# A change to a kernel

A Trainium2 kernel in raw Bass. Each change is traced through the code before it is run; then its result is given, and at the end why.

## The inputs

From the reference program:

~~~python
kernel_name = 'mk_xattn_ffn_d1_seqx_r4_1ac5d1'
~~~

The reference program's inputs, by name, type and shape:

~~~text
x: float32 [8, 256, 512]
ctx_2048: float32 [8, 256, 512]
_lenS2: int32 [8]
L0_xattn_w_q: float32 [512, 512]
L0_xattn_b_q: float32 [512]
L0_xattn_w_k: float32 [512, 512]
L0_xattn_b_k: float32 [512]
L0_xattn_w_v: float32 [512, 512]
L0_xattn_b_v: float32 [512]
L0_xattn_w_k_img: float32 [512, 512]
L0_xattn_b_k_img: float32 [512]
L0_xattn_w_v_img: float32 [512, 512]
L0_xattn_b_v_img: float32 [512]
L0_xattn_w_o: float32 [512, 512]
L0_xattn_b_o: float32 [512]
L0_xattn_g_q: float32 [512]
L0_xattn_g_k: float32 [512]
L0_xattn_g_k_img: float32 [512]
L0_ffn_router_weight: float32 [8, 512]
L0_ffn_router_bias: float32 [8]
L0_ffn_gate_up_proj: float32 [8, 512, 1024]
L0_ffn_gate_up_proj_bias: float32 [8, 1024]
L0_ffn_down_proj: float32 [8, 512, 512]
L0_ffn_down_proj_bias: float32 [8, 512]
~~~

## The kernel

This version passes the check below. Parts that the changes do not touch are left out, as marked.

~~~python
from contextlib import ExitStack
import numpy as np
import concourse.bass as bass
from concourse import mybir
F32 = mybir.dt.float32
F32R = mybir.dt.float32r
BF16 = mybir.dt.bfloat16
U32 = mybir.dt.uint32
I32 = mybir.dt.int32
ALU = mybir.AluOpType
ACT = mybir.ActivationFunctionType
AX = mybir.AxisListType.X
B = 8
S = 256
D = 512
NH = 16
HD = 32
C = 4
NE = 8
T = 2048
LN_EPS = 1e-5
RMS_EPS = 1e-6
SCALE = 1.0 / float(np.sqrt(np.float32(HD)))
ALPHA = 1.702
LIMIT = 7.0
NT = 23
ER = 2048
RW = 520
SKIP = 4096
TR = NE * ER // 128
GW = 2048
DW = 2056
def program(nc, x, ctxT, wqkvo, bias, bd3, rwT, wga, wgb, wd, cst, cm, out):
    qs = [nc.dram_tensor(f"qs{b}", (2, HD, NH * S), F32, kind="Internal").ap() for b in range(B)]
    ks = [nc.dram_tensor(f"ks{b}", (2, HD, NH * S), F32, kind="Internal").ap() for b in range(B)]
    vs = [nc.dram_tensor(f"vs{b}", (128, 2 * D), F32, kind="Internal").ap() for b in range(B)]
    hb = nc.dram_tensor("hb", (T, RW), F32, kind="Internal").ap()
    slot = nc.dram_tensor("slot", ((TR + 1) * 128, 1), F32, kind="Internal").ap()
    with ExitStack() as top:
        queues = {n: [] for n in ("tensor", "vector", "scalar", "gpsimd", "sync")}
        done = {n: top.enter_context(nc.semaphore(f"done_{n}")) for n in ("tensor", "vector", "scalar", "gpsimd")}
        count = {n: 0 for n in done}
        dsem = {}
        dcount = {}
        def op(eng, fn, *waits):
            count[eng] += 1
            queues[eng].append((fn, [w for w in waits if w is not None], done[eng], 1))
            return (done[eng], count[eng])
        def pe(fn, *waits):
            return op("tensor", fn, *waits)
        def dve(fn, *waits):
            return op("vector", fn, *waits)
        def act(fn, *waits):
            return op("scalar", fn, *waits)
        def pool(fn, *waits):
            return op("gpsimd", fn, *waits)
        def dma(eng, key, fn, *waits):
            if key not in dsem:
                dsem[key] = top.enter_context(nc.semaphore(f"d_{key}"))
                dcount[key] = 0
            dcount[key] += 16
            queues[eng].append((fn, [w for w in waits if w is not None], dsem[key], 16))
            return (dsem[key], dcount[key])
        def load(key, dst, src, *waits, eng="sync"):
            return dma(eng, key, lambda e: e.dma_start(dst, src), *waits)
        def sb(ctx, name, shape, dt=F32, side=None):
            return ctx.enter_context(nc.sbuf_tensor(name, shape, dt, side=side))
        bank = [top.enter_context(nc.psum_tensor(f"bank{i}", [128, 512], F32)) for i in range(8)]
# ... lines 69 to 86 left out
        IOTA = cmt[:, 0:32].rearrange("p (t j e) -> p t j e", t=2, j=2)
        IO8 = cmt[:, 0:8]
        EBASE = cmt[:, 32:40]
        RB = cmt[:, 40:56]
        PIDX = cmt[:, 56:57]
        MH = cmt[0:24, 57:58]
        ML = cmt[0:24, 58:59]
        TI8 = cmt[:, 136:136 + 8 * NT].rearrange("p (i e) -> p i e", e=8)
        IT8 = cmt[:, 320:320 + 8 * NT].rearrange("p (i e) -> p i e", e=8)
        TOK = cmt[:, 504:520]
        SPT = cmt[:, 60:61]
        SPR = cmt[:, 61:62]
        skips = sb(top, "skips", [128, TR + 1])
        t_skip = pool(lambda e: e.memset(skips[:], float(SKIP)))
        t_slot = load("slot", slot.rearrange("(p n) o -> p (n o)", p=128), skips[:], t_skip)
        t_run = dve(lambda e: e.tensor_copy(run[:], EBASE), t_cm)
        agenda = {}
        now = [0]
        def after(n, fn):
            agenda.setdefault(now[0] + n, []).append(fn)
        def step_on():
            now[0] += 1
            todo = agenda.setdefault(now[0], [])
            while todo:
                todo.pop(0)()
            del agenda[now[0]]
        def mm3(o, lh, ll, rh, rl):
            def emit(e):
                n = len(lh)
                last = None
                for c in range(n):
                    for j, (a, b) in enumerate(((lh[c], rh[c]), (lh[c], rl[c]), (ll[c], rh[c]))):
                        last = nc.tensor.matmul(o, a, b, start=(c == 0 and j == 0), stop=(c == n - 1 and j == 2))
                return last
            return emit
        def transposes(o, src, n, np_=128, w=128):
            def emit(e):
                for k in range(n):
                    last = nc.tensor.transpose(o[:, k * np_:(k + 1) * np_], src[:, k * w:(k + 1) * w],
                                               ident[0:np_, 0:np_])
                return last
            return emit
        def split_psum(hi, lo, src, ready, *waits):
            th = act(lambda e: e.activation(hi, src, ACT.Copy), ready, *waits)
            tl = dve(lambda e: e.tensor_tensor(lo, src, hi.bitcast(F32), ALU.subtract), th)
            return th, tl
        v_out = [None] * B
        q_out = [None] * B
        k_out = [None] * B
        wo_ctx = ExitStack()
        whi3 = sb(wo_ctx, "wohi", [128, C * D], F32R)
        wlo3 = sb(wo_ctx, "wolo", [128, C * D], F32R)
        bo = sb(wo_ctx, "bo", [128, D])
        bdh = sb(wo_ctx, "bdh", [24, D], F32R)
        bds = sb(wo_ctx, "bds", [24, D], F32R)
        qst = [sb(wo_ctx, "qst0", [128, NH, S], F32R)]
        early = ExitStack()
        wraw = [sb(early, f"wraw{i}", [128, C * D], side="right") for i in range(2)]
        bdr = sb(early, "bdr", [24, D], side="right")
        bdl = sb(early, "bdl", [24, D], side="right")
        mx = [sb(wo_ctx, f"mx{i}", [128, 2, NH]) for i in range(2)]
        st_in = {}
        st_free = [None] * 3
        v_in = {}
        vb = []
        v_free = []
        def load_values(b):
            v_in[b] = load(f"vb{b % 3}", vb[b % 3][:], vs[b], v_out[b], *st_free[b % 3], *v_free)
        def load_stacks(b, pace):
            i = b % 3
            w = list(st_free[i])
            def part(dst, src, tok, quad, plane):
                st_in[b] = load(f"st{i}", dst[i][32 * quad:32 * quad + 32, :, :].bitcast(F32)
                                .rearrange("p h n -> p (h n)"), src[b][plane], tok[b], *w)
            parts = [lambda q=q, p=p: part(qst, qs, q_out, q, p) for q, p in enumerate((0, 0, 1))] + \
                    [lambda q=q, p=p: part(kst, ks, k_out, q, p) for q, p in enumerate((0, 1, 0))]
            if b:
                parts.append(lambda: load_values(b))
            for n, fn in enumerate(parts):
                if pace:
                    after(pace * n + 1, fn)
                else:
                    fn()
        mx_t = {}
        mx_free = [[], []]
        def head(b, cb, h4):
            return h4 * 4 + cb
        def score_max(b, n, k=None):
            cb, h4 = divmod(n, 4)
            s_ = head(b, cb, h4)
            i = b % 3
            if k is None:
                k = (0, 1, 5)[(NH * b + n) % 3]
            def emit(e):
                for t in range(2):
                    last = nc.tensor.matmul(bank[k][:, t * 256:(t + 1) * 256],
                                            qst[i][0:96, s_, t * 128:(t + 1) * 128], kst[i][0:96, s_, :],
                                            start=True, stop=True)
                return last
            g = pe(emit, st_in[b], *free[k])
            def reduce():
                d_ = dve(lambda e: e.tensor_reduce(mx[b % 2][:, :, n], bank[k][:].rearrange("p (t n) -> p t n", t=2),
                                                   AX, ALU.max), g, *mx_free[b % 2])
                free[k] = [d_]
                mx_t[(b, n // 8)] = d_
            free[k] = None
            after(1, reduce)
        with ExitStack() as ctx:
            WH = [sb(ctx, f"wh{i}", [128, C * D], F32R) for i in range(3)] + [whi3]
            WL = [sb(ctx, f"wl{i}", [128, C * D], F32R) for i in range(3)] + [wlo3]
            bi = [sb(ctx, f"bi{i}", [128, D]) for i in range(5)]
            xt = [sb(ctx, f"xt{i}", [128, 2, D]) for i in range(2)]
            st6 = sb(ctx, "st6", [128, 2, 6])
            mv = sb(ctx, "mv", [128, 2, 2])
            ve = sb(ctx, "ve", [128, 2])
            rs = sb(ctx, "rs", [128, 2])
            hn = [sb(ctx, f"hn{i}", [128, D]) for i in range(2)]
            hth = [qst[0][:, 0:4, :], sb(ctx, "hth1", [128, C, S], F32R)]
            htl = [qst[0][:, 4:8, :], sb(ctx, "htl1", [128, C, S], F32R)]
            cr = [sb(ctx, f"cr{i}", [128, C * S]) for i in range(2)]
            cth = [qst[0][:, 8:12, :].rearrange("p c n -> p (c n)"), sb(ctx, "cth1", [128, C * S], F32R)]
            ctl = [qst[0][:, 12:16, :].rearrange("p c n -> p (c n)"), sb(ctx, "ctl1", [128, C * S], F32R)]
            pf = [sb(ctx, f"pf{i}", [128, D]) for i in range(4)]
            sqj = sb(ctx, "sqj", [128, D])
            ss = [sb(ctx, f"ss{i}", [128, 1]) for i in range(4)]
            sr = [sb(ctx, f"sr{i}", [128, 1]) for i in range(4)]
            qth = [sb(ctx, f"qth{i}", [128, C, S], F32R) for i in range(2)]
            qtl = [sb(ctx, f"qtl{i}", [128, C, S], F32R) for i in range(2)]
            vt = [sb(ctx, f"vt{i}", [128, 2 * D]) for i in range(2)]
            x_in = {}
            x_free = [None, None]
            c_in = {}
# ... lines 219 to 222 left out
            def load_batch(b):
                p = b % 2
                x_in[b] = load(f"x{p}", xt[p][:], x[b * S:(b + 1) * S, :].rearrange("(t p) d -> p t d", p=128), x_free[p])
                c_in[b] = load(f"c{p}", cr[p][:], ctxT[b], *c_free[p])
            load_batch(0)
            b_in = None
            w_t = {}
            def load_w(i, p, *waits):
                return load(f"w{p}", wraw[p][:], wqkvo[i], *waits)
            def split_w(i, p, ready):
                th = act(lambda e: e.activation(WH[i][:], wraw[p][:], ACT.Copy), ready)
                tl = dve(lambda e: e.tensor_tensor(WL[i][:], wraw[p][:], WH[i][:].bitcast(F32), ALU.subtract), th)
                w_t[i] = (th, tl)
                return tl
            w0 = load_w(0, 0)
            w1 = load_w(1, 1)
            for i, dst in enumerate(bi):
                b_in = load("bi", dst[:], bias[i])
            b_in = load("bi", bo[:], bias[5])
            t_bd = load("bd", bdr[:], bd3)
            load_batch(1)
# ... lines 244 to 246 left out
            def mbank():
                ring["m"] += 1
                return (ring["m"] - 1) % 4
            def tbank():
                ring["t"] += 1
                return 4 + (ring["t"] - 1) % 4
            def layer_norm(b):
                p = b % 2
                for t in range(2):
                    s_ = dve(lambda e, t=t: e.bn_stats(st6[:, t, :], xt[p][:, t, :]), x_in[b], ln_free[0])
                for t in range(2):
                    a_ = dve(lambda e, t=t: e.bn_aggr(mv[:, t, :], st6[:, t, :]), s_)
                v_ = dve(lambda e: e.tensor_scalar(ve[:], mv[:, :, 1], LN_EPS, None, ALU.add), a_)
                ln_r[0] = pool(lambda e: e.tensor_tensor(rs[:], ve[:], half[:], ALU.pow), v_, t_half)
            def ln_scale(b):
                p = b % 2
                for t in range(2):
                    n_ = dve(lambda e, t=t: e.tensor_scalar(hn[t][:], xt[p][:, t, :], mv[:, t, 0:1], rs[:, t:t + 1],
                                                            ALU.subtract, ALU.mult), ln_r[0], hn_free[t])
                    ln_t[(b, t)] = n_
                ln_free[0] = n_
                x_free[p] = n_
# ... lines 269 to 271 left out
            def ln_transposes(b):
                p = b % 2
                turned = []
                for t in range(2):
                    k = tbank()
                    g = pe(transposes(bank[k], hn[t], 4), ln_t[(b, t)], t_id, *free[k])
                    hn_free[t] = g
                    turned.append((k, g))
                def evacuate():
                    for t, (k, g) in enumerate(turned):
                        src = bank[k][:].rearrange("p (c n) -> p c n", c=4)
                        th, tl = split_psum(hth[p][:, :, t * 128:(t + 1) * 128], htl[p][:, :, t * 128:(t + 1) * 128],
                                            src, g, ht_free[p])
                        free[k] = [th, tl]
                    ht_t[b] = (th, tl)
# ... lines 287 to 289 left out
            def ctx_split(b):
                p = b % 2
                th = act(lambda e: e.activation(cth[p][:], cr[p][:], ACT.Copy), c_in[b], ct_free[p])
                tl = dve(lambda e: e.tensor_tensor(ctl[p][:], cr[p][:], cth[p][:].bitcast(F32), ALU.subtract), th)
                ct_t[b] = (th, tl)
                c_free[p] = [th, tl]
# ... lines 296 to 304 left out
            def bd_split():
                th = act(lambda e: e.activation(bdh[:], bdr[:], ACT.Copy), t_bd)
                tl = dve(lambda e: e.tensor_tensor(bdl[:], bdr[:], bdh[:].bitcast(F32), ALU.subtract), th)
                tm = dve(lambda e: e.tensor_scalar(bdl[:], bdl[:], ML, None, ALU.mult), tl, t_cm)
                return dve(lambda e: e.scalar_tensor_tensor(out=bds[:], in0=bdh[:].bitcast(F32), scalar=MH, in1=bdl[:],
                                                            op0=ALU.mult, op1=ALU.add), tm)
# ... lines 311 to 314 left out
            def project(b, kind, t):
                nonlocal units
                p = b % 2
                k = mbank()
                if kind == 0:
                    lh = [hth[p][:, c, t * 128:(t + 1) * 128] for c in range(C)]
                    ll = [htl[p][:, c, t * 128:(t + 1) * 128] for c in range(C)]
                    ready = ht_t[b]
                else:
                    lh = [cth[p][:, c * S + t * 128:c * S + (t + 1) * 128] for c in range(C)]
                    ll = [ctl[p][:, c * S + t * 128:c * S + (t + 1) * 128] for c in range(C)]
                    ready = ct_t[b]
                rh = [WH[kind][:, c * D:(c + 1) * D] for c in range(C)]
                rl = [WL[kind][:, c * D:(c + 1) * D] for c in range(C)]
                g = pe(mm3(bank[k][:], lh, ll, rh, rl), *ready, *w_t[kind], *free[k])
                if t == 1 and kind == 0:
                    ht_free[p] = g
                if t == 1 and kind == 2:
                    ct_free[p] = g
                if kind == 2:
                    def bias_v():
                        a = dve(lambda e: e.tensor_tensor(vt[p][:, t * D:(t + 1) * D], bank[k][:], bi[2][:], ALU.add),
                                g, b_in, vt_free[p])
                        free[k] = [a]
                        if t == 1:
                            vt_free[p] = v_out[b] = load(f"v{p}", vs[b], vt[p][:], a)
                    after(1, bias_v)
                    return
                u = units % 4
                units += 1
                def bias():
                    a = dve(lambda e: e.tensor_tensor(pf[u][:], bank[k][:], bi[kind][:], ALU.add), g, b_in, pf_free[u])
                    free[k] = [a]
                    s_ = act(lambda e: e.activation(sqj[:], pf[u][:], ACT.Square, accum_out=ss[u][:]), a)
                    def root():
                        m_ = dve(lambda e: e.tensor_scalar(ss[u][:], ss[u][:], 1.0 / D, RMS_EPS, ALU.mult, ALU.add), s_)
                        r_ = pool(lambda e: e.tensor_tensor(sr[u][:], ss[u][:], half[:, 0:1], ALU.pow), m_, t_half)
                        after(1, lambda: normalise(b, kind, t, u, r_))
                    after(1, root)
                after(1, bias)
            def normalise(b, kind, t, u, r_):
                n_ = dve(lambda e: e.scalar_tensor_tensor(out=pf[u][:], in0=pf[u][:], scalar=sr[u][:, 0:1],
                                                          in1=bi[3 + kind][:], op0=ALU.mult, op1=ALU.mult), r_)
                after(1, lambda: to_heads(b, kind, t, u, n_))
            def to_heads(b, kind, t, u, n_):
                k = tbank()
                g = pe(transposes(bank[k], pf[u], 4), n_, *free[k])
                pf_free[u] = g
                src = bank[k][:].rearrange("p (c n) -> p c n", c=4)
                def evacuate():
                    th, tl = split_psum(qth[kind][:, :, t * 128:(t + 1) * 128], qtl[kind][:, :, t * 128:(t + 1) * 128],
                                        src, g, qt_free[kind])
                    free[k] = [th, tl]
                    if t == 1:
                        store_heads(b, kind, th, tl)
                after(1, evacuate)
            def store_heads(b, kind, th, tl):
                dst = (qs if kind == 0 else ks)[b]
                for n, (tile, tok) in enumerate(((qth[kind], th), (qtl[kind], tl))):
                    for h4 in range(4):
                        o = dst[n].rearrange("d (h m) -> d h m", h=4)[:, h4, :]
                        i = tile[32 * h4:32 * h4 + 32, :, :].bitcast(F32).rearrange("p c n -> p (c n)")
                        z = load(f"s{kind}", o, i, tok)
                qt_free[kind] = z
                (q_out if kind == 0 else k_out)[b] = z
            one_t = []
            for b in range(B):
                for n, (kind, t) in enumerate(((0, 0), (1, 0), (2, 0), (0, 1), (1, 1), (2, 1))):
                    step_on()
                    if b == B - 1 and n == 0:
                        st_free[0] = [ht_free[0], ct_free[0], *w_t[2], *w_t[3], t_bds]
                        load_stacks(0, 0)
                        one_t.append(dve(lambda e: e.memset(kst[0][96:97, :, :].bitcast(F32), 1.0), *st_free[0]))
                    project(b, kind, t)
                    if b == B - 1 and n >= 3:
                        score_max(0, n - 3, tbank())
                    if b + 1 < B:
                        if n == 0 and b > 0:
                            load_batch(b + 1)
                        elif n == 1:
                            layer_norm(b + 1)
                        elif n == 2:
                            ln_scale(b + 1)
                            ctx_split(b + 1)
                        elif n == 3:
                            after(1, ln_transposes(b + 1))
                    if b == 0 and n == 4:
                        split_w(3, 1, w3)
                        t_bds = bd_split()
                        early.close()
                        kst = [sb(wo_ctx, "kst0", [128, NH, S], F32R, side="right")]
            for n in range(6):
                step_on()
                score_max(0, n + 3, tbank())
            step_on()
            over_a = [(done[n], count[n]) for n in ("tensor", "vector", "scalar", "gpsimd")] + \
                     [(dsem[k], dcount[k]) for k in ("s0", "s1", "v0", "v1")]
        with ExitStack() as ctx:
            qst += [sb(ctx, f"qst{i}", [128, NH, S], F32R) for i in (1, 2)]
            kst += [sb(ctx, f"kst{i}", [128, NH, S], F32R) for i in (1, 2)]
            vb += [sb(ctx, f"vb{i}", [128, 2 * D]) for i in range(3)]
            nm = [sb(ctx, f"nm{i}", [8, 2, 128]) for i in range(2)]
            pt = [sb(ctx, f"pt{i}", [128, 512]) for i in range(6)]
            rec = [sb(ctx, f"rec{i}", [128, S]) for i in range(1)]
            of = [sb(ctx, f"of{i}", [128, S]) for i in range(2)]
            oh_ = [sb(ctx, f"oh{i}", [128, C, S], F32R) for i in range(2)]
            ol_ = [sb(ctx, f"ol{i}", [128, C, S], F32R) for i in range(2)]
            xb = [sb(ctx, f"xb{i}", [128, D]) for i in range(4)]
            hr = [sb(ctx, f"hr{i}", [128, RW]) for i in range(2)]
            h2t = [sb(ctx, f"h2t{i}", [128, 512]) for i in range(2)]
            st6B = sb(ctx, "st6b", [128, 6])
            mvB = [sb(ctx, f"mvb{i}", [128, 2]) for i in range(2)]
            veB = [sb(ctx, f"veb{i}", [128, 1]) for i in range(2)]
            rsB = [sb(ctx, f"rsb{i}", [128, 1]) for i in range(2)]
            nmB = [sb(ctx, f"nmb{i}", [128, 1]) for i in range(2)]
            nm_free = [None, None]
            lg = sb(ctx, "lg", [128, 2, NE])
            m8 = sb(ctx, "m8", [128, 2, 8])
            ix = sb(ctx, "ix", [128, 2, 8], U32)
            ixf = sb(ctx, "ixf", [128, 2, 8])
            oht = sb(ctx, "oht", [128, 2, 2, NE])
            dd = sb(ctx, "dd", [128, 2])
            ee = sb(ctx, "ee", [128, 2])
            se = sb(ctx, "se", [128, 2])
            wa = sb(ctx, "wa", [128, 2])
            wb = sb(ctx, "wb", [128, 2])
            tmp8 = sb(ctx, "tmp8", [128, 2, NE])
            M = sb(ctx, "M", [128, 2, NE], BF16)
            pos = sb(ctx, "pos", [128, 2, NE])
            pr = sb(ctx, "pr", [128, 2, 2, NE])
            sl = sb(ctx, "sl", [128, 4])
            si = [sb(ctx, f"si{i}", [128, 4], U32) for i in range(2)]
            sc3 = sb(ctx, "sc3", [128, 2, 3, NE])
            s3t = sb(ctx, "s3t", [24, 256], F32R)
            ob = [sb(ctx, f"ob{i}", [128, D]) for i in range(2)]
            m_in = {}
            v_free += over_a
            st_free[1] = st_free[2] = over_a
            for i in range(1, 3):
                one_t.append(dve(lambda e, i=i: e.memset(kst[i][96:97, :, :].bitcast(F32), 1.0), *over_a))
            def send_max(b, half_):
                k = 6
                def emit(e):
                    for t in range(2):
                        last = nc.tensor.transpose(bank[k][0:8, t * 128:(t + 1) * 128],
                                                   mx[b % 2][:, t, 8 * half_:8 * half_ + 8], ident[:])
                    return last
                g = pe(emit, mx_t[(b, half_)], *free[k])
                if half_:
                    mx_free[b % 2] = [g]
                a_ = act(lambda e: e.activation(nm[half_][:].rearrange("h t n -> h (t n)"), bank[k][0:8, 0:256],
                                                ACT.Copy, scale=-1.0), g, m_in.get((b - 1, half_)), *(over_a if b == 0 else ()))
                free[k] = [a_]
                row = qst[b % 3][96:97, :, :].bitcast(F32).rearrange("p (h c) n -> p c h n", c=4)
                for j in range(2):
                    m_in[(b, half_)] = load(f"m{half_}", row[:, 2 * half_ + j, :, :],
                                            nm[half_][4 * j:4 * j + 4, :, :].rearrange("h t n -> h (t n)"), a_)
            pt_free = [None] * 6
            pt_t = {}
            pn = [0]
            def probs(b, n):
                cb, h4 = divmod(n, 4)
                s_ = head(b, cb, h4)
                i = b % 3
                k = 2 + n % 2
                u = pn[0] % 6
                pn[0] += 1
                def emit(e):
                    for t in range(2):
                        last = nc.tensor.matmul(bank[k][:, t * 256:(t + 1) * 256],
                                                kst[i][0:97, s_, t * 128:(t + 1) * 128], qst[i][0:97, s_, :],
                                                start=True, stop=True)
                    return last
                g = pe(emit, st_in[b], m_in[(b, n // 8)], one_t[b % 3], *free[k])
                a_ = act(lambda e: e.activation(pt[u][:], bank[k][:], ACT.Exp, scale=SCALE), g, pt_free[u])
                free[k] = [a_]
                pt_t[(b, n)] = (u, a_)
                return g
            o_t = {}
            of_free = [None, None]
            o_free = [None, None]
            gn = [0]
            def values(b, g4):
                k = 4
                f = gn[0] % 2
                gn[0] += 1
                us = [pt_t[(b, 4 * g4 + j)] for j in range(4)]
                def emit(e):
                    for half_ in range(2):
                        for t in range(2):
                            for j in range(4):
                                lhs = onef[:] if half_ else vb[b % 3][:, t * D + g4 * 128 + 32 * j:t * D + g4 * 128 + 32 * j + 32]
                                last = nc.tensor.matmul(bank[k][32 * j:32 * j + 32, half_ * 256:half_ * 256 + 256], lhs,
                                                        pt[us[j][0]][:, t * 256:(t + 1) * 256],
                                                        start=(t == 0), stop=(t == 1))
                    return last
                g = pe(emit, *[u[1] for u in us], v_in[b], t_onef, *free[k])
                for u in us:
                    pt_free[u[0]] = g
                free[k] = None
                rs_ = []
                def invert(a):
                    rs_.append(dve(lambda e: e.reciprocal(rec[0][:, a:a + 128], bank[k][:, 256 + a:384 + a]), g))
                def divide():
                    m_ = dve(lambda e: e.tensor_tensor(of[f][:], bank[k][:, 0:256], rec[0][:], ALU.mult), rs_[1], of_free[f])
                    free[k] = [m_]
                    h_ = act(lambda e: e.activation(oh_[b % 2][:, g4, :], of[f][:], ACT.Copy), m_, o_free[b % 2])
                    l_ = pool(lambda e: e.tensor_tensor(ol_[b % 2][:, g4, :], of[f][:], oh_[b % 2][:, g4, :].bitcast(F32),
                                                        ALU.subtract), h_, o_free[b % 2])
                    of_free[f] = l_
                    o_t[b] = (h_, l_)
                after(1, lambda: invert(0))
                after(2, lambda: invert(128))
                after(3, divide)
                return g
            xb_free = [None] * 4
            xb_in = {}
            hr_free = [None, None]
            x2_t = {}
            h2_t = {}
            ob_free = [None, None]
            base_out = []
            lg_t = {}
            def load_x(b):
                for t in range(2):
                    u = 2 * (b % 2) + t
                    z = load(f"xb{u}", xb[u][:], x[b * S + t * 128:b * S + (t + 1) * 128, :], xb_free[u],
                             *(over_a if b < 2 else ()))
                    def add_bo(t=t, u=u, z=z):
                        xb_in[(b, t)] = pool(lambda e: e.tensor_tensor(xb[u][:], xb[u][:], bo[:], ALU.add), z, b_in)
                    if b < 2:
                        add_bo()
                    else:
                        after(6, add_bo)
            def out_project(b, t):
                k = 6 + t
                lh = [oh_[b % 2][:, c, t * 128:(t + 1) * 128] for c in range(C)]
                ll = [ol_[b % 2][:, c, t * 128:(t + 1) * 128] for c in range(C)]
                rh = [whi3[:, c * D:(c + 1) * D] for c in range(C)]
                rl = [wlo3[:, c * D:(c + 1) * D] for c in range(C)]
                g = pe(mm3(bank[k][:], lh, ll, rh, rl), *o_t[b], *w_t[3], *free[k])
                if t == 1:
                    o_free[b % 2] = g
                free[k] = None
                u = 2 * (b % 2) + t
                def residual():
                    a_ = dve(lambda e: e.tensor_tensor(xb[u][:], bank[k][:], xb[u][:], ALU.add), g, xb_in[(b, t)])
                    free[k] = [a_]
                    s_ = dve(lambda e: e.bn_stats(st6B[:], xb[u][:]), a_)
                    s_ = dve(lambda e: e.bn_aggr(mvB[t][:], st6B[:]), s_, nm_free[t])
                    v_ = dve(lambda e: e.tensor_scalar(veB[t][:], mvB[t][:, 1:2], LN_EPS, None, ALU.add), s_)
                    r_ = pool(lambda e: e.tensor_tensor(rsB[t][:], veB[t][:], half[:, 0:1], ALU.pow), v_, nm_free[t])
                    def scale():
                        n_ = dve(lambda e: e.tensor_scalar(nmB[t][:], mvB[t][:, 0:1], rsB[t][:, 0:1], -1.0,
                                                           ALU.mult, ALU.mult), r_, nm_free[t])
                        h_ = act(lambda e: e.activation(hr[t][:, 0:512], xb[u][:], ACT.Identity, scale=rsB[t][:, 0:1],
                                                        bias=nmB[t][:, 0:1]), n_, hr_free[t])
                        nm_free[t] = h_
                        h2_t[(b, t)] = h_
                    after(2, scale)
                after(1, residual)
            h2t_free = [None, None]
            def router_turn(b, t):
                k = 7
                g = pe(transposes(bank[k], hr[t], 4), h2_t[(b, t)], *free[k])
                a_ = act(lambda e: e.activation(h2t[t][:], bank[k][:], ACT.Copy), g, h2t_free[t])
                free[k] = [a_]
                h2t_t[t] = a_
            h2t_t = [None, None]
            def router(b, t):
                k = 6
                def emit(e):
                    for c in range(C):
                        last = nc.tensor.matmul(bank[k][:, t * 8:t * 8 + 8], h2t[t][:, c * 128:(c + 1) * 128],
                                                rw[:, c * NE:(c + 1) * NE], start=(c == 0), stop=(c == C - 1))
                    return last
                g = pe(emit, h2t_t[t], t_rw, *free[k])
                h2t_free[t] = g
                free[k] = [g]
                lg_t[(b, t)] = g
            rk = [None]
            si_free = [None, None]
            def choose(b):
                k2 = 6
                c_ = dve(lambda e: e.tensor_tensor(lg[:].rearrange("p t e -> p (t e)"), bank[k2][:, 0:16], RB, ALU.add),
# ... lines 600 to 610 left out
                M_ = dve(lambda e: e.tensor_tensor(M[:], oht[:, :, 0, :], oht[:, :, 1, :], ALU.add), o_, rk[0])
# ... lines 612 to 630 left out
            def rank(b, M_):
                k = 7
                def emit(e):
                    r = bank[k]
                    nc.tensor.matmul(r[:, 0:8], tri[:], M[:, 0, :], start=True, stop=True)
                    nc.tensor.matmul(r[:, 8:16], tri[:], M[:, 1, :], start=True, stop=False)
                    nc.tensor.matmul(r[:, 8:16], ones[:], M[:, 0, :], start=False, stop=True)
                    nc.tensor.matmul(r[:, 16:24], ones[:], M[:, 0, :], start=True, stop=False)
                    return nc.tensor.matmul(r[:, 16:24], ones[:], M[:, 1, :], start=False, stop=True)
                g = pe(emit, M_, t_tri, t_ones, *free[k])
                rk[0] = g
                free[k] = None
                return g
            def place(b, g, y_):
                k = 7
                p_ = dve(lambda e: e.tensor_tensor(pos[:], bank[k][:, 0:16].rearrange("p (t e) -> p t e", t=2),
                                                   run[:].unsqueeze(1).to_broadcast([128, 2, NE]), ALU.add), g, t_run, run_t[0])
                n_ = dve(lambda e: e.tensor_tensor(run[:], bank[k][:, 16:24], run[:], ALU.add), p_)
                run_t[0] = n_
                free[k] = [n_]
                q_ = dve(lambda e: e.tensor_tensor(pr[:], oht[:], pos[:].unsqueeze(2).to_broadcast([128, 2, 2, NE]), ALU.mult), p_)
                r_ = dve(lambda e: e.tensor_reduce(sl[:], pr[:].rearrange("p t j e -> p (t j) e"), AX, ALU.add), q_)
                i_ = dve(lambda e: e.tensor_copy(si[b % 2][:], sl[:]), r_, si_free[b % 2])
                for t in range(2):
                    for j in range(2):
                        n = 2 * t + j
                        z = dma("gpsimd", f"sc{b % 2}", lambda e, n=n, t=t: e.indirect_dma_start(
                            slot, bass.IndirectOffsetOnAxis(ap=si[b % 2][:, n:n + 1], axis=0),
                            TOK[:, 2 * b + t:2 * b + t + 1], None), i_, t_slot)
                    hr_free[t] = load(f"hr{t}", hb[b * S + t * 128:b * S + (t + 1) * 128, :], hr[t][:], y_)
                si_free[b % 2] = z
            run_t = [None]
            def turn_scores(b, z2):
                k = 6
                def emit(e):
                    for t in range(2):
                        last = nc.tensor.transpose(bank[k][0:24, t * 128:(t + 1) * 128],
                                                   sc3[:, t, :, :].rearrange("p a e -> p (a e)"), ident[:])
                    return last
                g = pe(emit, z2, *free[k])
                s3_free[0] = g
                a_ = act(lambda e: e.activation(s3t[:], bank[k][0:24, 0:256], ACT.Copy), g, s3t_free[0])
                free[k] = [a_]
                return a_
            def add_bias(b, a_):
                gs = []
                for t in range(2):
                    k = 7 - t
                    g = pe(lambda e, t=t, k=k: nc.tensor.matmul(bank[k][:], s3t[:, t * 128:(t + 1) * 128], bds[:],
                                                                start=True, stop=True), a_, t_bds, *free[k])
                    free[k] = None
                    gs.append(g)
                s3t_free[0] = g
                def store():
                    for t in range(2):
                        k = 7 - t
                        d_ = dve(lambda e, t=t, k=k: e.tensor_tensor(ob[t][:], bank[k][:], xb[2 * (b % 2) + t][:], ALU.add), gs[t], ob_free[t])
                        free[k] = [d_]
                        xb_free[2 * (b % 2) + t] = d_
                        ob_free[t] = load(f"ob{t}", out[b * S + t * 128:b * S + (t + 1) * 128, :], ob[t][:], d_)
                    base_out.append(ob_free[0])
                    base_out.append(ob_free[1])
                    if b + 2 < B:
                        load_x(b + 2)
                after(1, store)
            load_values(0)
            load_stacks(1, 1)
            after(8, lambda: load_x(0))
            after(9, lambda: load_stacks(2, 2))
            after(16, lambda: load_x(1))
            def route(b):
                keep = {}
                def first():
                    keep["M"], keep["e"], keep["o"] = choose(b)
                def second():
                    keep["g"] = rank(b, keep["M"])
                    keep["y"], keep["z"] = weigh(b, keep["e"], keep["o"])
                def third():
                    place(b, keep["g"], keep["y"])
                    keep["a"] = turn_scores(b, keep["z"])
                for n, fn in ((0, lambda: out_project(b, 0)), (1, lambda: out_project(b, 1)),
                              (4, lambda: router_turn(b, 0)), (5, lambda: router_turn(b, 1)),
                              (6, lambda: router(b, 0)), (7, lambda: router(b, 1)), (8, first), (10, second),
                              (12, third), (14, lambda: add_bias(b, keep["a"]))):
                    after(n, fn)
            for step in range(-1, B + 2):
                bB, bC, bD = step + 1, step, step - 1
                for n in range(9 if step < 0 else 0, NH):
                    if bD == B - 1 and n == 6:
                        after(1, lambda: route(B - 1))
                    if bD < B - 1 and n == 7 and bD >= 0:
                        after(1, lambda bD=bD: route(bD))
                    step_on()
                    if bB < B:
                        score_max(bB, n)
                        if n == 10:
                            send_max(bB, 0)
                    if 0 <= bC < B:
                        probs(bC, n)
                        if n == 2:
                            send_max(bC, 1)
                    if 0 <= bD < B and n == 1:
                        gv = values(bD, 3)
                        if bD + 3 < B:
                            st_free[bD % 3] = [gv]
                            load_stacks(bD + 3, 2)
                    if 0 <= bC < B and n >= 5 and n % 4 == 1:
                        values(bC, n // 4 - 1)
            assert not agenda
            over_b = [(done[n], count[n]) for n in ("tensor", "vector", "scalar", "gpsimd")] + base_out[-2:] + \
                     [(dsem[k], dcount[k]) for k in ("sc0", "sc1", "hr0", "hr1")]
        wo_ctx.close()
        with ExitStack() as ctx:
            raw = [sb(ctx, f"raw{i}", [128, DW]) for i in range(3)]
            wh = [sb(ctx, f"eh{i}", [128, 3, GW], F32R) for i in range(2)]
            wl = [sb(ctx, f"el{i}", [128, 3, GW], F32R) for i in range(2)]
            gb = [sb(ctx, f"gb{i}", [128, 8]) for i in range(2)]
            xs = [sb(ctx, f"xs{i}", [128, 2, RW]) for i in range(2)]
            xh = [sb(ctx, f"xh{i}", [128, C, S], F32R) for i in range(2)]
            xl = [sb(ctx, f"xl{i}", [128, C, S], F32R) for i in range(2)]
            ga = [sb(ctx, f"ga{i}", [128, S]) for i in range(3)]
            up = [sb(ctx, f"up{i}", [128, S]) for i in range(3)]
# ... lines 753 to 778 left out
            def bc(ap, n):
                return ap.unsqueeze(2).to_broadcast([128, NT, n])
            def ch(fn, *w):
                last[0] = dve(fn, last[0], *w)
                return last[0]
# ... lines 784 to 802 left out
            t_gi = ch(lambda e: e.tensor_copy(gi[:], gk[:, 2:3]))
            t_tab = dma("gpsimd", "tab", lambda e: e.indirect_dma_start(
                tab[:], None, slot.rearrange("(a n) o -> a (n o)", n=128),
                bass.IndirectOffsetOnAxis(ap=gi[0:2 * NT, :], axis=0)), t_gi, *over_b)
# ... lines 807 to 811 left out
            t_wx = ch(lambda e: e.tensor_copy(wx[:], ba[:]))
            g_ids = pe(lambda e: nc.tensor.transpose(bank[0][:, 0:2 * NT], tab[:], ident[0:2 * NT, 0:2 * NT]), t_tab, *free[0])
            ch(lambda e: e.tensor_copy(ids[:], bank[0][:, 0:2 * NT]), g_ids)
            free[0] = [last[0]]
# ... lines 816 to 825 left out
            def gather(key, dst, src, idx, *w):
                return dma("gpsimd", key, lambda e: e.indirect_dma_start(
                    dst, None, src, bass.IndirectOffsetOnAxis(ap=idx, axis=0)), *w)
            def fetch_x(i):
                for r in range(2):
                    z = gather(f"xs{i % 2}", xs[i % 2][:, r, :], hb, gx[:, 2 * i + r:2 * i + r + 1], t_gx, *xs_free[i % 2],
                               *(over_b if i < 2 else ()))
                xs_in[i] = z
            def fetch_w(i, part):
                src = (wga, wgb, wd)[part]
                n = DW if part == 1 else GW
                z = gather(f"raw{part}", raw[part][:, 0:n], src, wx[:, i:i + 1], t_wx, *(raw_free[part] or ()),
                           *(over_b if i == 0 else ()))
                w_in[(i, part)] = z
            w_in = {}
            def split_high(i, part):
                p = i % 2
                th = act(lambda e: e.activation(wh[p][:, part, :], raw[part][:, 0:GW], ACT.Copy), w_in[(i, part)],
                         wh_free[p][part])
                w_hi[(i, part)] = th
            def split_low(i, part):
                p = i % 2
                th = w_hi[(i, part)]
                if part == 1:
                    tb = dve(lambda e: e.tensor_copy(gb[p][:], raw[1][:, GW:DW]), w_in[(i, 1)], *(gb_free[p] or ()))
                tl = dve(lambda e: e.tensor_tensor(wl[p][:, part, :], raw[part][:, 0:GW], wh[p][:, part, :].bitcast(F32),
                                                   ALU.subtract), th)
                raw_free[part] = [th, tl]
                w_ok[(i, part)] = [th, tl] + ([tb] if part == 1 else [])
                if i + 1 < NT:
                    fetch_w(i + 1, part)
# ... lines 857 to 880 left out
            def gate_up(i, m):
# ... lines 882 to 885 left out
                def emit(e):
                    for h in range(2):
                        o = bank[k][:, h * 256:(h + 1) * 256]
                        for c in range(C):
                            off = (c % 2) * 1024 + h * 512 + m * 128
                            lh = wh[p][:, c // 2, off:off + 128]
                            ll = wl[p][:, c // 2, off:off + 128]
                            nc.tensor.matmul(o, lh, xh[p][:, c, :], start=(c == 0), stop=False)
                            nc.tensor.matmul(o, lh, xl[p][:, c, :], start=False, stop=False)
                            last_ = nc.tensor.matmul(o, ll, xh[p][:, c, :], start=False, stop=(c == C - 1))
                    return last_
                g = pe(emit, *x_ok[i], *w_ok[(i, 0)], *w_ok[(i, 1)], *free[k])
# ... lines 898 to 924 left out
            def activate_low(n):
                i, m = divmod(n, C)
                if not 0 <= i < NT:
                    return
                p = i % 2
                q = n % 3
                h_ = stage[n]
                l_ = dve(lambda e: e.tensor_tensor(al[p][:, m, :], sg[q][:], ah[p][:, m, :].bitcast(F32), ALU.subtract), h_)
                sg_free[q] = l_
                a_ok[i] = (h_, l_)
# ... lines 935 to 951 left out
            def add_rows(i, toks):
                p = i % 2
                prev = add_t[0]
                for r in range(2):
                    z = dma("gpsimd", f"add{p}", lambda e, r=r: e.indirect_dma_start(
                        out, bass.IndirectOffsetOnAxis(ap=ti[:, 2 * i + r:2 * i + r + 1], axis=0), ys[r][:], None,
                        bounds_check=T - 1, oob_is_err=False, compute_op=ALU.add), toks[r], t_ti, *(prev or base_out))
                for r in range(2):
                    ys_free[r] = z
                add_t[0] = [z]
# ... lines 962 to 969 left out
            for i in range(NT + 1):
                for m in range(C):
# ... lines 972 to 989 left out
                    if m == 3 and i > 0:
                        add_rows(i - 1, [y0, down(i - 1, 1)])
            queues["sync"].append((None, [add_t[0][0]] + base_out[-2:], None, 0))
        block = top.enter_context(nc.Block())
        def drive(name):
            def body(e):
                seen = {}
                for fn, waits, sem, n in queues[name]:
                    for s, v in waits:
                        if seen.get(id(s), 0) < v:
                            e.wait_ge(s, v)
                            seen[id(s)] = v
                    if fn is not None:
                        fn(e).then_inc(sem, n)
            return body
        block.tensor(drive("tensor"))
        block.vector(drive("vector"))
        block.scalar(drive("scalar"))
        block.gpsimd(drive("gpsimd"))
        block.sync(drive("sync"))
def constants():
# ... lines 1011 to 1015 left out
    cm[:, 0:32] = np.tile(np.arange(8), 4)
# ... lines 1017 to 1024 left out
    cm[:, 320:320 + 8 * NT] = np.tile(np.arange(8), NT)
    cm[:, 504:520] = p[:, None] + 128 * np.arange(16)[None, :]
    return cst, cm
def kernel(**inputs):
# ... lines 1029 to 1035 left out
    cm[:, 40:56] = np.tile(g[f + "router_bias"], 2)[None, :]
# ... lines 1037 to 1056 left out
    args = [nc.dram_tensor(k, v.shape, _mybir.dt.from_np(v.dtype), kind="ExternalInput").ap() for k, v in arrays.items()]
    args.append(nc.dram_tensor("out_0", (T, D), _mybir.dt.float32, kind="ExternalOutput").ap())
# ... lines 1059 to 1062 left out
~~~

## The check

Each version is built for the chip and then run in the instruction-level simulator with its race detector on. The run must end, and the outputs must be finite and agree with the reference within bounds. A version can fail by a data race, a semaphore race, a deadlock, NaN or inf, wrong values, a read of memory that it has not written, or a refusal by the build. The simulator fills memory that was never written with NaN and refuses most reads of bytes that still belong to an earlier tile.

## Change 1, to the kernel above

~~~diff
--- before.py
+++ after.py
@@ -160,7 +160,7 @@
                                 .rearrange("p h n -> p (h n)"), src[b][plane], tok[b], *w)
             parts = [lambda q=q, p=p: part(qst, qs, q_out, q, p) for q, p in enumerate((0, 0, 1))] + \
                     [lambda q=q, p=p: part(kst, ks, k_out, q, p) for q, p in enumerate((0, 1, 0))]
-            if b:
+            if b > 1:
                 parts.append(lambda: load_values(b))
             for n, fn in enumerate(parts):
                 if pace:
@@ -377,14 +377,12 @@
                         z = load(f"s{kind}", o, i, tok)
                 qt_free[kind] = z
                 (q_out if kind == 0 else k_out)[b] = z
-            one_t = []
             for b in range(B):
                 for n, (kind, t) in enumerate(((0, 0), (1, 0), (2, 0), (0, 1), (1, 1), (2, 1))):
                     step_on()
                     if b == B - 1 and n == 0:
                         st_free[0] = [ht_free[0], ct_free[0], *w_t[2], *w_t[3], t_bds]
                         load_stacks(0, 0)
-                        one_t.append(dve(lambda e: e.memset(kst[0][96:97, :, :].bitcast(F32), 1.0), *st_free[0]))
                     project(b, kind, t)
                     if b == B - 1 and n >= 3:
                         score_max(0, n - 3, tbank())
@@ -403,15 +401,11 @@
                         t_bds = bd_split()
                         early.close()
                         kst = [sb(wo_ctx, "kst0", [128, NH, S], F32R, side="right")]
-            for n in range(6):
-                step_on()
-                score_max(0, n + 3, tbank())
-            step_on()
-            over_a = [(done[n], count[n]) for n in ("tensor", "vector", "scalar", "gpsimd")] + \
-                     [(dsem[k], dcount[k]) for k in ("s0", "s1", "v0", "v1")]
+            projected = (done["tensor"], count["tensor"])
         with ExitStack() as ctx:
-            qst += [sb(ctx, f"qst{i}", [128, NH, S], F32R) for i in (1, 2)]
-            kst += [sb(ctx, f"kst{i}", [128, NH, S], F32R) for i in (1, 2)]
+            for i in (1, 2):
+                qst.append(sb(ctx, f"qst{i}", [128, NH, S], F32R))
+                kst.append(sb(ctx, f"kst{i}", [128, NH, S], F32R))
             vb += [sb(ctx, f"vb{i}", [128, 2 * D]) for i in range(3)]
             nm = [sb(ctx, f"nm{i}", [8, 2, 128]) for i in range(2)]
             pt = [sb(ctx, f"pt{i}", [128, 512]) for i in range(6)]
@@ -447,11 +441,21 @@
             sc3 = sb(ctx, "sc3", [128, 2, 3, NE])
             s3t = sb(ctx, "s3t", [24, 256], F32R)
             ob = [sb(ctx, f"ob{i}", [128, D]) for i in range(2)]
+            st_free[1] = [projected]
+            load_stacks(1, 1)
+            for n in range(6):
+                step_on()
+                score_max(0, n + 3, tbank())
+            step_on()
+            over_a = [(done[n], count[n]) for n in ("tensor", "vector", "scalar", "gpsimd")] + \
+                     [(dsem[k], dcount[k]) for k in ("s0", "s1", "v0", "v1")]
             m_in = {}
             v_free += over_a
-            st_free[1] = st_free[2] = over_a
-            for i in range(1, 3):
-                one_t.append(dve(lambda e, i=i: e.memset(kst[i][96:97, :, :].bitcast(F32), 1.0), *over_a))
+            st_free[2] = over_a
+            one_t = []
+            for i, w in enumerate((st_free[0], st_free[1], over_a)):
+                one_t.append(pool(lambda e, i=i: e.memset(kst[i][96:97, :, :].bitcast(F32), 1.0), *w,
+                                  (done["gpsimd"], count["gpsimd"])))
             def send_max(b, half_):
                 k = 6
                 def emit(e):
@@ -541,7 +545,7 @@
                     z = load(f"xb{u}", xb[u][:], x[b * S + t * 128:b * S + (t + 1) * 128, :], xb_free[u],
                              *(over_a if b < 2 else ()))
                     def add_bo(t=t, u=u, z=z):
-                        xb_in[(b, t)] = pool(lambda e: e.tensor_tensor(xb[u][:], xb[u][:], bo[:], ALU.add), z, b_in)
+                        xb_in[(b, t)] = pool(lambda e: e.tensor_tensor(xb[u][:], xb[u][:], bo[:], ALU.add), z, b_in, one_t[2])
                     if b < 2:
                         add_bo()
                     else:
@@ -694,7 +698,7 @@
                         load_x(b + 2)
                 after(1, store)
             load_values(0)
-            load_stacks(1, 1)
+            load_values(1)
             after(8, lambda: load_x(0))
             after(9, lambda: load_stacks(2, 2))
             after(16, lambda: load_x(1))
~~~

### Trace

1. The diff in order.
   - `load_stacks`: value load appended only for b > 1.
   - Phase A: the DVE memset of `kst[0]` row 96 and the early `one_t` are gone.
   - The six `score_max` steps and `over_a` move below the phase B allocations; `projected` is the tensor count after the batch loop.
   - Allocation order becomes qst1, kst1, qst2, kst2.
   - `st_free[1] = [projected]`, and `load_stacks(1, 1)` runs before the seven steps.
   - Three row-96 memsets go to Pool, each also waiting on the previous Pool count.
   - `add_bo` gains `one_t[2]`.
   - `load_values(1)` replaces the later `load_stacks(1, 1)`.

2. Value loads. For b = 0 the explicit `load_values(0)` stays. For b = 1 the explicit call sets `v_in[1]` before `values(1, 0)`. For b = 2 to 7 the part is appended. Each batch gets exactly one load. The one for b = 1 waits on `v_out[1]`, `projected` and `v_free`, which was extended with `over_a` earlier, so vb1 is not filled before phase A ends.

3. Which bytes do qst1 and kst1 take? Call X the left-side address where phase A's `ctx` starts. It allocates wh0, wh1, wh2, wl0, wl1, wl2, each 4*512*4 = 8192 bytes. A stack tile is 16*256*4 = 16384 bytes. After phase A closes, qst1 is X to X+16K (wh0, wh1) and kst1 is X+16K to X+32K (wh2, wl0). qst2 covers wl1 and wl2; kst2 starts at X+48K, over the `bi` tiles and on. In the old order kst1 would have been at X+48K; the new order keeps both early tiles inside weight space.

4. Can the early loads overwrite weights still in use? WH and WL are written by ACT and DVE in `split_w` and read by `mm3`. The last reader is `project(7, 2, 1)`, whose `pe` call is made directly at b = 7, n = 5, followed by `score_max(0, 2)`. `projected` is the count after both. The Trainium skill's TensorE page ("Matmul & The Clock Gate") states that matmuls complete in program order, so this count covers all weight reads. The writers are covered because each projection waited on `*w_t[kind]`. The later `to_heads` transposes read `pf` and `ident`, beyond X+48K or outside the region.

5. Phase A leftovers run during the seven steps: bias, pow, normalise, transposes, splits, stores. They touch `bi`, `pf`, `ss`, `sr`, `qth`, `qtl`, `vt`. All follow the six weight tiles, so none lies in X to X+32K. The closures hold handles of a closed context; that already holds for nearly every lambda, since `drive` calls them after the contexts have closed. Nothing issued before `over_a` writes qst2, kst2, vb or pt.

6. Is there a cycle on the sync queue? The six st1 loads land at steps +1 to +6, among the stores of batch 7, and wait on `projected`. Tensor up to that count needs st0 loads, x and c loads, the weight, bias and constant loads, and earlier stores, all queued ahead. The PSUM frees it needs come from DVE and ACT operations whose DMA waits are earlier stores and the bias loads. No dependency leads to an entry behind the st1 loads. `q_out[1]` and `k_out[1]` were set long before, so `tok[b]` is not None.

7. st1 semaphore: six loads give 96, and `st_in[1]` ends at 96. The first reader is `score_max(1, 0)`: the seven n values 9 to 15 of step -1 pass first, then n = 0 of step 0. All six parts are issued by then. For batch 2, parts start at +9, with offsets 1 to 13, ending at +22; `score_max(2, 0)` comes at +24.

8. Removed DVE memsets carried `over_a` on the DVE queue. Does a DVE write in phase B now lack it? Up to step 0, n = 5, phase B's DVE work is `score_max` reductions into `mx`, which lives in `wo_ctx`. The next is `invert(0)`, writing `rec[0]`, waiting on g of `values(0, 0)`. That g waits on `v_in[0]`, whose load waits on every entry of `over_a`. The DVE queue inherits the order; later writes to `of`, `lg`, `ob` follow it.

9. ACT first writes `nm` in `send_max(0, 0)`, which still has `over_a` for b = 0; `pt` writes come after it. The xb loads keep their own `over_a`. The qst1 row-96 load for batch 1 follows an ACT instruction behind that wait, so wh0 and wh1 are long dead.

10. The Pool memsets. Row 96 of kst0 lies over wraw, whose last readers are in `st_free[0]` (`w_t[2]`, `w_t[3]`). Row 96 of kst1 lies over wh2 and wl0, covered by `projected`. Row 96 of kst2 waits on `over_a`. The operands are fp32 views in SBUF starting at partition 96, and memset is an ordinary GpSimd operation there. The loads write partitions 0 to 95 only, and `score_max` reads 0:96, so nothing overlaps row 96 before `probs`.

11. Can a Pool increment meet the wrong wait? The skill's GPSIMD page says consecutive Pool instructions are no barrier between the cores, and a memset on partition 96 is served by one core. Suppose memset 0 could finish before the last pow: then `over_a`'s Pool count could be met wrongly. The extra `(done["gpsimd"], count["gpsimd"])` is evaluated before `op` increments, so it names the preceding operation and forces its completion. Memsets 1 and 2 chain likewise. The next Pool instructions are the two `add_bo` of `load_x(0)` at step +8, before the subtraction of `values(0, 0)`; both carry `one_t[2]`. No self-wait occurs.

12. Readers of row 96: `probs(b, n)` waits on `one_t[b % 3]`, and the list has three entries in order 0, 1, 2. The first `probs` is issued at step 0, after all three. Later batches reuse the ones, since loads never touch that kst row.

13. PSUM: the moved `score_max` calls use `tbank()` in the same sequence with the same `free` handling; `step_on` runs seven times as before. Total SBUF is unchanged because only the order differs. The unseen parts of `choose` and `weigh` run after the order of step 8 exists.

14. No fault was found. The riskiest access is the early DMA into qst1 and kst1; `projected`, together with the order `qst.append` then `kst.append`, closes it. The Pool count hazard is closed by the chained wait. The forecast is a pass, with some doubt left for allocator placement.

Verdict before the run: it passes the check (chance of passing: 86 in 100).

### Result

The version passed the check.

## Why change 1 passed

A near version failed with a data race:

~~~text
RaceCondition: Serialization hazard (Pool instruction with Q7 core 6 writing SBUF partitions 96-111 then Pool instruction with Q7 core 0 writing SBUF partitions 96-111): the earlier instruction is Pool instruction #46 and engine Pool is only synchronized with Pool instructions through #45 when the current instruction issues; two Q7 cores both reading, or both writing, the same 16 SBUF partitions at the same time can corrupt data and hang the Pool engine (seen on trn2 hardware). Make the Pool engine wait for the earlier instruction's completion before it issues the current one.
Earlier instruction:
[cut]
~~~

From that version to this one:

~~~diff
--- before.py
+++ after.py
@@ -455,5 +455,6 @@
             one_t = []
             for i, w in enumerate((st_free[0], st_free[1], over_a)):
-                one_t.append(pool(lambda e, i=i: e.memset(kst[i][96:97, :, :].bitcast(F32), 1.0), *w))
+                one_t.append(pool(lambda e, i=i: e.memset(kst[i][96:97, :, :].bitcast(F32), 1.0), *w,
+                                  (done["gpsimd"], count["gpsimd"])))
             def send_max(b, half_):
                 k = 6
@@ -545,5 +546,5 @@
                              *(over_a if b < 2 else ()))
                     def add_bo(t=t, u=u, z=z):
-                        xb_in[(b, t)] = pool(lambda e: e.tensor_tensor(xb[u][:], xb[u][:], bo[:], ALU.add), z, b_in)
+                        xb_in[(b, t)] = pool(lambda e: e.tensor_tensor(xb[u][:], xb[u][:], bo[:], ALU.add), z, b_in, one_t[2])
                     if b < 2:
                         add_bo()
~~~

The easiest break is on Pool. The change moves the row-96 memsets there from DVE, between instructions starting at partition 0. By the settled rule, Q7 cores count from the operand's start partition: a 128-partition operation serves 96-111 with core 6, a memset of `kst[i][96:97, :, :]` with core 0. The message supplies the hazard: two cores writing the same 16 partitions. The GPSIMD page adds that consecutive Pool instructions are no barrier.

The near version's first memset had only `*w`, here `st_free[0]`, which names no Pool completion. Pool #46, "core 6 writing SBUF partitions 96-111", is likely the last `ALU.pow` into `sr`, and the core 0 writer the first memset; the message does not name the pair. `(done["gpsimd"], count["gpsimd"])`, evaluated before `op` increments the count, waits for that previous instruction.

The opposite border is the last memset followed by the `add_bo` of `load_x(0)`, core 0 then core 6. `one_t[2]` closes it; its removal alone was not run.

The early loads into `qst1` and `kst1` rest on `st_free[1] = [projected]`: `mm3` is the last reader of those weight bytes, and the TensorE page has matmuls complete in program order.

On a chip. No chip run of this version is shown, and a pass in the simulator leaves that open.

The trace in hindsight. The forecast was right. Step 11 decided it by finding both added waits, but for a wrong reason: it feared that "`over_a`'s Pool count could be met wrongly", which cannot happen, since a Pool instruction completes only when all eight cores are done, and never derived the clash of core 6 with core 0 on partitions 96-111, the hazard shown by the near run.

Step 3 is false in "In the old order kst1 would have been at X+48K": after qst1 and qst2, 16K each, it would be at X+32K, over wl1 and wl2. Step 14 therefore credits the allocation order wrongly; in either order both early tiles lie in weight space, and `projected` closes the access.

The pass settles step 14's doubt about allocator placement for the simulator only.

To carry over. When a memset on a slice starting at partition 96 moves to Pool, work out which Q7 core serves those partitions in it and in its Pool neighbours on both sides. Where the cores differ, look for a wait on the earlier instruction's completion.
